# A change to a kernel

A Trainium2 kernel in raw Bass. Each change is traced through the code before it is run; then its result is given, and at the end why.

## The inputs

From the reference program:

~~~python
kernel_name = 'mk_sandwich_d1_jaxref_r8_614a85'
_drawn_inputs = setup_inputs
def setup_inputs(seed: int=0):
    np.random.seed(seed)
    _w = jnp.asarray
    def _L0_attn_setup():
        import jax, jax.numpy as jnp
        import numpy as np
        DIM = 128
        key = jax.random.key(seed)
        kx, kw = jax.random.split(key)
        x = jax.random.normal(kx, (4, 256, DIM), dtype=jnp.float32)
        W_qkv = jax.random.normal(kw, (3 * DIM, DIM), dtype=jnp.float32) * DIM ** (-0.5)
        return {'x': x, 'W_qkv': W_qkv}
    _L0_attn_in = _L0_attn_setup()
    def _L0_ffn_setup():
        import jax, jax.numpy as jnp
        import numpy as np
        D_IN, D_HID = (128, 512)
        def _ternary(key, shape):
            return jax.random.randint(key, shape, -1, 2).astype(jnp.float32)
        def _tlin(x, w, s):
            return jnp.einsum('bsi,oi->bso', x, w) * s
        key = jax.random.key(seed)
        ks = jax.random.split(key, 12)
        inv = lambda fan: 1.0 / np.sqrt(fan).astype(np.float32)
        return {'x': jax.random.normal(ks[0], (4, 256, D_IN), dtype=jnp.float32), 'w1_w': _ternary(ks[1], (D_HID, D_IN)), 'w1_s': jax.random.uniform(ks[2], (D_HID,), dtype=jnp.float32) * inv(D_IN), 'w2_w': _ternary(ks[3], (D_HID, D_IN)), 'w2_s': jax.random.uniform(ks[4], (D_HID,), dtype=jnp.float32) * inv(D_IN), 'h1_w': _ternary(ks[5], (D_HID, D_HID)), 'h1_s': jax.random.uniform(ks[6], (D_HID,), dtype=jnp.float32) * inv(D_HID), 'h2_w': _ternary(ks[7], (D_HID, D_HID)), 'h2_s': jax.random.uniform(ks[8], (D_HID,), dtype=jnp.float32) * inv(D_HID), 'w3_w': _ternary(ks[9], (D_IN, D_HID)), 'w3_s': jax.random.uniform(ks[10], (D_IN,), dtype=jnp.float32) * inv(D_HID)}
    _L0_ffn_in = _L0_ffn_setup()
    _d = {'L0_attn_x': _L0_attn_in['x'], 'L0_attn_W_qkv': _L0_attn_in['W_qkv'], 'L0_ffn_w1_w': _L0_ffn_in['w1_w'], 'L0_ffn_w1_s': _L0_ffn_in['w1_s'], 'L0_ffn_w2_w': _L0_ffn_in['w2_w'], 'L0_ffn_w2_s': _L0_ffn_in['w2_s'], 'L0_ffn_h1_w': _L0_ffn_in['h1_w'], 'L0_ffn_h1_s': _L0_ffn_in['h1_s'], 'L0_ffn_h2_w': _L0_ffn_in['h2_w'], 'L0_ffn_h2_s': _L0_ffn_in['h2_s'], 'L0_ffn_w3_w': _L0_ffn_in['w3_w'], 'L0_ffn_w3_s': _L0_ffn_in['w3_s']}
    _x0 = _d['L0_attn_x']
    _d['L0_attn_x'] = jax.random.normal(jax.random.fold_in(jax.random.key(seed), 1), (8, 256, 128), dtype=_x0.dtype)
    del _x0
    return _d
def setup_inputs(seed=0):
    import zlib
    import numpy as np
    out = dict(_drawn_inputs(seed))
    spreads = {}
    factors = {}
    for name, (base, spread) in spreads.items():
        noise = np.random.default_rng([zlib.crc32(name.encode()), seed]).standard_normal(out[name].shape)
        drawn = base * np.exp(spread * noise) if base else spread * noise
        out[name] = jnp.asarray(drawn.astype(out[name].dtype))
    for name, factor in factors.items():
        out[name] = (out[name] * factor).astype(out[name].dtype)
    return out
~~~

## The kernel

This version passes the check below. Parts that the changes do not touch are left out, as marked.

~~~python
from contextlib import ExitStack
import numpy as np
import concourse.bass as bass
from concourse import mybir
P = 128
BATCHES, SEQ, D = 8, 256, 128
HID = 512
TILES = BATCHES * SEQ // P
KT = HID // P
EPS = 1e-5
SCALE = float(D) ** -0.5
SIZES = (2, 4, 4, 4, 2)
BLOCKS = len(SIZES)
LAST = BLOCKS - 1
TB = max(SIZES)
TOK = TB * P
T0 = [sum(SIZES[:b]) for b in range(BLOCKS + 1)]
G0 = [t // 2 for t in T0]
def width(b):
    return SIZES[b] * P
def tiles(b):
    return slice(T0[b], T0[b + 1])
def batches(b):
    return range(SIZES[b] // 2)
S_W1, S_W2, S_H1, S_H2, S_W3 = 0, KT, 2 * KT, 3 * KT, 4 * KT
N_SCALES = 4 * KT + 1
def sandwich_kernel(nc, x, w_attn, w12, h1, h2, w3, scales, out):
    f32, f32r = mybir.dt.float32, mybir.dt.float32r
    ACT, ALU = mybir.ActivationFunctionType, mybir.AluOpType
    AX = mybir.AxisListType.X
# ... lines 31 to 33 left out
    with ctx:
        def sb(name, shape, dt=f32):
            return ctx.enter_context(nc.sbuf_tensor(name, shape, dt))
        def bank(name):
            return ctx.enter_context(nc.psum_tensor(name, [P, 512], f32))
        def sem(name):
            return ctx.enter_context(nc.semaphore(name))
# ... lines 41 to 60 left out
        LOW_PARTS = ((0, 3), (3, 6))
# ... lines 62 to 79 left out
        act_full = sb("act_full", [P, KT, TOK])
        a_hi = [sb(f"a{n}_hi", [P, KT, TOK], f32r) for n in (1, 2, 3)]
        a_lo = [sb(f"a{n}_lo", [P, KT, TOK], f32r) for n in (1, 2, 3)]
        yT = sb("yT", [P, TOK])
        F = [bank(f"F{i}") for i in range(4)]
        A = [bank(f"A{i}") for i in range(4)]
        class Lane:
            pass
        def attention_buffers(n):
            b = Lane()
            b.xn, b.probs = sb(f"xn_{n}", [P, TB, D]), sb(f"probs_{n}", [P, TB, SEQ])
            b.xT, b.gT, b.v = sb(f"xT_{n}", [P, TOK]), sb(f"gT_{n}", [P, TOK]), sb(f"v_{n}", [P, TOK])
            b.pT = sb(f"pT_{n}", [P, 2, TOK])
            return b
        half = TOK // 2
        borrowed, odd, even = Lane(), attention_buffers("odd"), attention_buffers("even")
        borrowed.xn = act_full[:, 1, 0:half].rearrange("p (t d) -> p t d", d=D)
        borrowed.probs = act_full[:, 2, :].rearrange("p (t m) -> p t m", m=SEQ)
        borrowed.xT, borrowed.gT = act_full[:, 0, 0:half], act_full[:, 0, half:TOK]
        borrowed.v, borrowed.pT = act_full[:, 1, half:TOK], act_full[:, 3:4, :]
        def up_banks(b, o):
            if b < LAST:
                return F[2 * (o % 2)], F[2 * (o % 2) + 1]
            return ((A[0], A[1]), (A[3], A[2]))[o % 2]
        def gated(b):
            return act_full if b < LAST else odd.pT[:, :, :].rearrange("p g (h t) -> p (g h) t", h=2)
        def full_of(n, b):
            return gated(b) if n == 0 else act_full
        class Banks:
            def __init__(self, xT, gT, v, scores, pT, o, x2T):
                self.xT, self.gT, self.v, self.scores, self.pT, self.o, self.x2T = xT, gT, v, scores, pT, o, x2T
        first_banks = Banks(F[0], F[1], F[2], (F[3],), (F[0],), F[1], F[3])
        third_banks = Banks(F[2], F[2], A[2], (A[2], A[2]), (A[3], A[1]), A[0], A[3])
        other_banks = Banks(A[1], A[1], A[2], (A[3], A[0]), (A[3], A[1]), A[0], A[3])
        def lane(b):
            return borrowed if b == 0 else (even, odd)[b % 2]
        def banks(b):
            return {0: first_banks, 2: third_banks}.get(b, other_banks)
        x_loaded = [sem(f"x_loaded{b}") for b in range(BLOCKS)]
        wa_loaded, w12_loaded, sc_loaded = sem("wa_loaded"), sem("w12_loaded"), sem("sc_loaded")
        h1_loaded, h2_loaded, w3_loaded = sem("h1_loaded"), sem("h2_loaded"), sem("w3_loaded")
        w12_rounded, h1_rounded, h2_rounded, w3_rounded = (
            sem("w12_rounded"), sem("h1_rounded"), sem("h2_rounded"), sem("w3_rounded"))
        warm_ready = sem("warm_ready")
        zeroed, ident_ready = sem("zeroed"), sem("ident_ready")
        qk_summed, qk_ready = sem("qk_summed"), sem("qk_ready")
        w3_diag_ready, w3_row_in_psum, w3_row_ready, w3_scaled_ready = (
            sem("w3_diag_ready"), sem("w3_row_in_psum"), sem("w3_row_ready"), sem("w3_scaled_ready"))
        low_by_act, low_by_dve, flags_in_psum, flags_ready = (
            sem("low_by_act"), sem("low_by_dve"), sem("flags_in_psum"), sem("flags_ready"))
        chain = sem("vector_chain")
        x1_shifted, y_centred = sem("x1_shifted"), sem("y_centred")
        var_ready = [sem(f"var_ready{i}") for i in range(4)]
        rstd_ready = [sem(f"rstd_ready{i}") for i in range(4)]
        xn_ready, xT_in_psum, gT_in_psum, v_in_psum = sem("xn_ready"), sem("xT_in_psum"), sem("gT_in_psum"), sem("v_in_psum")
        xT_by_act, gT_by_act, v_by_act, pT_by_act = sem("xT_by_act"), sem("gT_by_act"), sem("v_by_act"), sem("pT_by_act")
        xT_by_dve, gT_by_dve, v_by_dve, pT_by_dve = sem("xT_by_dve"), sem("gT_by_dve"), sem("v_by_dve"), sem("pT_by_dve")
        scores_ready, max_ready, probs_ready, sums_ready = sem("scores_ready"), sem("max_ready"), sem("probs_ready"), sem("sums_ready")
        pT_in_psum = sem("pT_in_psum")
        o_in_psum, x1_ready, xn2_ready = sem("o_in_psum"), sem("x1_ready"), sem("xn2_ready")
        x2T_in_psum, x2T_hi_ready, x2T_ready = sem("x2T_in_psum"), sem("x2T_hi_ready"), sem("x2T_ready")
        up_in_psum, silu_ready = sem("up_in_psum"), sem("silu_ready")
        h1_in_psum, h2_in_psum, yT_in_psum = sem("h1_in_psum"), sem("h2_in_psum"), sem("yT_in_psum")
        a_full = [sem(f"a{n}_full") for n in (1, 2, 3)]
        a_hi_ready = [sem(f"a{n}_hi_ready") for n in (1, 2, 3)]
        a_lo_pool = [sem(f"a{n}_lo_pool") for n in (1, 2, 3)]
        a_lo_dve = [sem(f"a{n}_lo_dve") for n in (1, 2, 3)]
        yT_ready, y_in_psum = sem("yT_ready"), sem("y_in_psum")
        y_shift_ready, yn_ready, out_ready, last_ready, out_stored = (
            sem("y_shift_ready"), sem("yn_ready"), sem("out_ready"), sem("last_ready"), sem("out_stored"))
        POOL_LO = ((0, 0, 0, 0, 0), (0, 0, 0, 0, 0), (0, 0, 0, 0, 0))
        A1, A2, A3 = range(3)
        def lo_done(n, b, o):
            on_pool = POOL_LO[n]
            if o < on_pool[b]:
                return a_lo_pool[n], sum(on_pool[:b]) + o + 1
            return a_lo_dve[n], KT * b - sum(on_pool[:b]) + o - on_pool[b] + 1
        LOW_ON_DVE = (0, 0, 1, 1, 1, 1)
        def low_half(n):
            if n < 1:
                raw, loaded = w12_raw[:, :], w12_loaded
            elif n < 3:
                raw, loaded = h1_raw[:, 2 * n - 2:2 * n, :].rearrange("p k o -> p (k o)"), h1_loaded
            elif n < 5:
                raw, loaded = h2_raw[:, 2 * n - 6:2 * n - 4, :].rearrange("p k o -> p (k o)"), h2_loaded
            else:
                raw, loaded = w3_raw[:, :], w3_loaded
            return raw.bitcast(mybir.dt.uint16).rearrange("p (n h) -> p n h", h=2)[:, :, 0], loaded
        XT, GT, V, PT = range(4)
        BY_DVE = ((0, 0, 0, 1, 1), (0, 0, 0, 1, 1), (0, 0, 0, 1, 1), (1, 1, 0, 1, 1, 1, 0, 1))
        BY = ((xT_by_act, xT_by_dve), (gT_by_act, gT_by_dve), (v_by_act, v_by_dve), (pT_by_act, pT_by_dve))
        def copied(kind, n):
            e = BY_DVE[kind][n]
            return BY[kind][e], sum(other == e for other in BY_DVE[kind][0:n + 1])
        def wait_copied(engine, kind, n):
            engine.wait_ge(*copied(kind, n))
        def xT_free(engine, b):
            if b > 2:
                engine.wait_ge(scores_ready, G0[b - 1])
                engine.wait_ge(v_in_psum, b - 1)
        def gT_free(engine, b):
            if b > 2:
                engine.wait_ge(scores_ready, G0[b - 1])
        def attended(engine, b):
            if b > 2:
                engine.wait_ge(o_in_psum, G0[b - 1])
        def last_bank(t):
            return (A[2], A[1], A[3], A[0])[t]
        def a_used(n, b):
            return ((h1_in_psum, KT * b), (h2_in_psum, KT * b), (yT_in_psum, b))[n]
        block = ctx.enter_context(nc.Block())
        @block.sync
        def _(sp):
            def load_x(b):
                sp.dma_start(xs[:, tiles(b), :].rearrange("p (g j) d -> p g (j d)", j=2),
                             x_view[:, G0[b]:G0[b + 1], :]).then_inc(x_loaded[b], 16)
            def store(b):
                sp.wait_ge(out_ready, b + 1)
                sp.dma_start(out_view[:, G0[b]:G0[b + 1], :],
                             outs[:, tiles(b), :].rearrange("p (g j) d -> p g (j d)", j=2)).then_inc(out_stored, 16)
            def store_last(t):
                g, j = G0[LAST] + t // 2, t % 2
                sp.wait_ge(last_ready, t + 1)
                sp.dma_start(out_view[:, g, j * D:(j + 1) * D], outs[:, T0[LAST] + t, :]).then_inc(out_stored, 16)
            load_x(0)
            sp.dma_start(wa_raw[:, :], w_attn).then_inc(wa_loaded, 16)
            load_x(1)
            sp.dma_start(sc[:, :], scales).then_inc(sc_loaded, 16)
            load_x(2)
            sp.dma_start(w12_raw[:, :], w12).then_inc(w12_loaded, 16)
            sp.dma_start(h1_raw[:, :, :], h1.rearrange("(k p) o -> p k o", p=P)).then_inc(h1_loaded, 16)
            sp.dma_start(h2_raw[:, :, :], h2.rearrange("(k p) o -> p k o", p=P)).then_inc(h2_loaded, 16)
            load_x(3)
            sp.dma_start(w3_raw[:, :], w3).then_inc(w3_loaded, 16)
            load_x(4)
            store(0)
            store(1)
            store(2)
            store(3)
            store_last(0)
            store_last(1)
            sp.wait_ge(out_stored, 16 * (LAST + SIZES[LAST]))
        @block.gpsimd
        def _(pool):
            nc.gpsimd.memset(warm[:, :], 0.0).then_inc(warm_ready, 1)
            nc.gpsimd.memset(ident[:, :], 0.0).then_inc(zeroed, 1)
            nc.gpsimd.memset(minus_half[:, :], -0.5).then_inc(zeroed, 1)
            nc.gpsimd.memset(ones[:, :], 1.0).then_inc(zeroed, 1)
            nc.gpsimd.memset(ones_sq[:, :], 1.0).then_inc(zeroed, 1)
            pool.wait_ge(zeroed, 4)
            nc.gpsimd.affine_select(out=ident[:, :], in_=ident[:, :], compare_op=ALU.not_equal, fill=1.0, base=0,
                                    pattern=[[-1, P]], channel_multiplier=1).then_inc(ident_ready, 1)
            def round_w12():
                nc.gpsimd.dma_start(w12_hi[:, :], w12).then_inc(w12_rounded, 16)
            def round_h1():
                nc.gpsimd.dma_start(h1_hi[:, :, :], h1.rearrange("(k p) o -> p k o", p=P)).then_inc(h1_rounded, 16)
            def round_h2():
                nc.gpsimd.dma_start(h2_hi[:, :, :], h2.rearrange("(k p) o -> p k o", p=P)).then_inc(h2_rounded, 16)
            def round_w3():
                nc.gpsimd.dma_start(w3_hi[:, :], w3).then_inc(w3_rounded, 16)
            def rsqrt(ln, b):
                pool.wait_ge(var_ready[ln], b + 1)
                nc.gpsimd.tensor_tensor(rstd[:, ln, tiles(b)], ve[:, ln, tiles(b)], minus_half[:, 0:SIZES[b]],
                                        ALU.pow).then_inc(rstd_ready[ln], 1)
            def rsqrt_last(t):
                n = T0[LAST] + t
                pool.wait_ge(var_ready[LN_Y], LAST + t + 1)
                nc.gpsimd.tensor_tensor(rstd[:, LN_Y, n:n + 1], ve[:, LN_Y, n:n + 1], minus_half[:, 0:1],
                                        ALU.pow).then_inc(rstd_ready[LN_Y], 1)
            def lo_part(n, b, o):
                c = slice(0, width(b))
                pool.wait_ge(a_hi_ready[n], KT * b + o + 1)
                pool.wait_ge(a_full[n], KT * b + o + 1)
                nc.gpsimd.tensor_tensor(a_lo[n][:, o, c], full_of(n, b)[:, o, c], a_hi[n][:, o, c].bitcast(f32),
                                        ALU.subtract).then_inc(a_lo_pool[n], 1)
            def last_add(b):
                pool.wait_ge(yn_ready, T0[b + 1])
                pool.wait_ge(x1_ready, b + 1)
                nc.gpsimd.tensor_tensor(outs[:, tiles(b), :], y_n[:, 0:SIZES[b], :], x1[:, tiles(b), :], ALU.add).then_inc(out_ready, 1)
            rsqrt(LN_X, 0)
            rsqrt(LN_X, 1)
            round_w12()
            rsqrt(LN_X, 2)
            round_h1()
            rsqrt(LN_O, 0)
            round_h2()
            rsqrt(LN_X1, 0)
            rsqrt(LN_O, 1)
            rsqrt(LN_X1, 1)
            round_w3()
            rsqrt(LN_X, 3)
            rsqrt(LN_O, 2)
            rsqrt(LN_Y, 0)
            rsqrt(LN_X1, 2)
            rsqrt(LN_X, 4)
            rsqrt(LN_O, 3)
            rsqrt(LN_Y, 1)
            last_add(0)
            rsqrt(LN_X1, 3)
            last_add(1)
            rsqrt(LN_O, 4)
            rsqrt(LN_Y, 2)
            rsqrt(LN_X1, 4)
            last_add(2)
            rsqrt(LN_Y, 3)
            last_add(3)
            rsqrt_last(0)
            rsqrt_last(1)
        @block.scalar
        def _(act):
            def hi_from_psum(dst, src, ready, n, done):
                act.wait_ge(ready, n)
                nc.scalar.activation(dst, src, ACT.Copy).then_inc(done, 1)
            def exps(b, g):
                act.wait_ge(max_ready, G0[b] + g + 1)
                if b > 2:
                    act.wait_ge(pT_in_psum, G0[b - 1])
                for j in range(2):
                    t = T0[b] + 2 * g + j
                    nc.scalar.activation(lane(b).probs[:, 2 * g + j, :], banks(b).scores[g][:, j * SEQ:(j + 1) * SEQ], ACT.Exp,
                                         bias=neg_max[:, t:t + 1], accum_out=sums[:, t:t + 1]).then_inc(probs_ready, 1)
            def xT_copy(b):
                c = slice(0, width(b))
                xT_free(act, b)
                hi_from_psum(lane(b).xT[:, c], banks(b).xT[:, c], xT_in_psum, b + 1, xT_by_act)
            def gT_copy(b):
                c = slice(0, width(b))
                gT_free(act, b)
                hi_from_psum(lane(b).gT[:, c], banks(b).gT[:, c], gT_in_psum, b + 1, gT_by_act)
            def v_copy(b):
                c = slice(0, width(b))
                attended(act, b)
                hi_from_psum(lane(b).v[:, c], banks(b).v[:, c], v_in_psum, b + 1, v_by_act)
            def pT_copy(b, g):
                attended(act, b)
                hi_from_psum(lane(b).pT[:, g, :], banks(b).pT[g][:, :], pT_in_psum, G0[b] + g + 1, pT_by_act)
            def x2T_high(b):
                c = slice(0, width(b))
                if b > 0:
                    act.wait_ge(up_in_psum, KT * b)
                hi_from_psum(x2T_hi[:, c], banks(b).x2T[:, c], x2T_in_psum, b + 1, x2T_hi_ready)
            def silu(b, o):
                c = slice(0, width(b))
                act.wait_ge(up_in_psum, KT * b + o + 1)
                if KT * b + o >= 2:
                    act.wait_ge(a_full[A1], KT * b + o - 1)
                if b == 0 and o == 0:
                    act.wait_ge(sc_loaded, 16)
                nc.scalar.activation(silu1[:, o % 2, c], up_banks(b, o)[0][:, c], ACT.Silu,
                                     scale=sc[:, S_W1 + o:S_W1 + o + 1]).then_inc(silu_ready, 1)
            def gelu(n, b, o):
                c = slice(0, width(b))
                s = (S_H1, S_H2)[n - 1] + o
                act.wait_ge((h1_in_psum, h2_in_psum)[n - 1], KT * b + o + 1)
                if n == A2 and b == LAST:
                    act.wait_ge(*lo_done(A3, b - 1, o))
                else:
                    act.wait_ge(*lo_done(n - 1, b, o))
                nc.scalar.activation(act_full[:, o, c], F[o][:, c], ACT.Gelu, scale=sc[:, s:s + 1]).then_inc(a_full[n], 1)
            def gelu_high(n, b, o):
                c = slice(0, width(b))
                s = (S_H1, S_H2)[n - 1] + o
                act.wait_ge((h1_in_psum, h2_in_psum)[n - 1], KT * b + o + 1)
                if b > 0:
                    act.wait_ge(*a_used(n, b))
                nc.scalar.activation(a_hi[n][:, o, c], F[o][:, c], ACT.Gelu, scale=sc[:, s:s + 1]).then_inc(a_hi_ready[n], 1)
            def scaled_yT(b):
                c = slice(0, width(b))
                act.wait_ge(yT_in_psum, b + 1)
                if b > 0:
                    act.wait_ge(y_in_psum, b)
                nc.scalar.activation(yT[:, c], A[2][:, c], ACT.Copy, scale=sc[:, S_W3:S_W3 + 1]).then_inc(yT_ready, 1)
            def y_normalised(b):
                act.wait_ge(y_shift_ready, b + 1)
                if b > 0:
                    act.wait_ge(out_ready, b)
                for t in range(SIZES[b]):
                    n = T0[b] + t
                    nc.scalar.activation(y_n[:, t, :], A[2][:, t * D:(t + 1) * D], ACT.Identity,
                                         bias=y_shift[:, n:n + 1], scale=rstd[:, LN_Y, n:n + 1]).then_inc(yn_ready, 1)
            def low_sum(n):
                half_words, loaded = low_half(n)
                act.wait_ge(loaded, 16)
                before = sum(not dve_has for dve_has in LOW_ON_DVE[0:n])
                if before > 0:
                    act.wait_ge(low_by_act, before)
                columns = KT * D if n == 5 else 2 * HID
                nc.scalar.activation(low_bits[:, 0:columns], half_words, ACT.Copy,
                                     accum_out=low_sums[:, n:n + 1]).then_inc(low_by_act, 1)
            def qk_copy():
                act.wait_ge(qk_summed, 1)
                nc.scalar.activation(qk[:, :], F[3][:, 0:D], ACT.Copy, scale=SCALE).then_inc(qk_ready, 1)
# ... lines 372 to 433 left out
            gelu(A3, 1, 3)
            silu(2, 0)
            silu(2, 1)
            exps(3, 0)
            exps(3, 1)
            silu(2, 2)
            pT_copy(3, 1)
            silu(2, 3)
            scaled_yT(1)
            gelu_high(A2, 2, 0)
            gelu_high(A2, 2, 1)
            gelu(A2, 2, 0)
            gelu(A2, 2, 1)
            gelu_high(A2, 2, 2)
            gelu(A2, 2, 2)
            gelu_high(A2, 2, 3)
            gelu(A2, 2, 3)
            y_normalised(1)
            gelu_high(A3, 2, 0)
            gelu_high(A3, 2, 1)
            gelu(A3, 2, 0)
            gelu(A3, 2, 1)
            x2T_high(3)
            gelu_high(A3, 2, 2)
            gelu(A3, 2, 2)
            gelu_high(A3, 2, 3)
            gelu(A3, 2, 3)
            silu(3, 0)
            silu(3, 1)
            exps(4, 0)
            silu(3, 2)
            scaled_yT(2)
            silu(3, 3)
            gelu_high(A2, 3, 0)
            gelu_high(A2, 3, 1)
            gelu(A2, 3, 0)
            gelu(A2, 3, 1)
            gelu_high(A2, 3, 2)
            gelu(A2, 3, 2)
            y_normalised(2)
            gelu_high(A2, 3, 3)
            x2T_high(4)
            gelu(A2, 3, 3)
            silu(4, 0)
            silu(4, 1)
            silu(4, 2)
            silu(4, 3)
            gelu_high(A3, 3, 0)
            gelu(A3, 3, 0)
            gelu_high(A3, 3, 1)
            gelu(A3, 3, 1)
            gelu_high(A3, 3, 2)
            gelu_high(A3, 3, 3)
            gelu(A3, 3, 2)
            gelu(A3, 3, 3)
            gelu_high(A2, 4, 0)
            gelu_high(A2, 4, 1)
            gelu(A2, 4, 0)
            gelu(A2, 4, 1)
            scaled_yT(3)
            gelu_high(A2, 4, 2)
            gelu(A2, 4, 2)
            gelu_high(A2, 4, 3)
            gelu(A2, 4, 3)
            gelu(A3, 4, 0)
            gelu(A3, 4, 1)
            y_normalised(3)
            gelu(A3, 4, 2)
            gelu(A3, 4, 3)
        @block.vector
        def _(dve):
            links = [0]
            def link(ins):
                links[0] += 1
                ins.then_inc(chain, 1)
                dve.wait_ge(chain, links[0])
            def lo_from(dst, full, hi, hi_sem, n, done):
                dve.wait_ge(hi_sem, n)
                nc.vector.tensor_tensor(dst, full, hi.bitcast(f32), ALU.subtract).then_inc(done, 1)
            def statistics(b, ln, tile):
                for t in range(SIZES[b]):
                    last = nc.vector.bn_stats(stats[:, ln, T0[b] + t, :], tile(t))
                link(last)
                for t in range(SIZES[b]):
                    last = nc.vector.bn_aggr(mv[:, ln, T0[b] + t, :], stats[:, ln, T0[b] + t, :])
                link(last)
            def variance(b, ln):
                nc.vector.tensor_scalar(ve[:, ln, tiles(b)], mv[:, ln, tiles(b), 1], EPS, None, ALU.add).then_inc(var_ready[ln], 1)
            def normalise(b, ln, src, dst, done):
                dve.wait_ge(rstd_ready[ln], b + 1)
                for t in range(SIZES[b]):
                    n = T0[b] + t
                    nc.vector.tensor_scalar(dst[:, t, :], src[:, n, :], mv[:, ln, n, 0:1], rstd[:, ln, n:n + 1],
                                            ALU.subtract, ALU.mult).then_inc(done, 1)
            def x_statistics(b):
                dve.wait_ge(x_loaded[b], 16)
                statistics(b, LN_X, lambda t: xs[:, T0[b] + t, :])
                variance(b, LN_X)
            def x_normalised(b):
                if b > 2:
                    dve.wait_ge(xT_in_psum, b - 1)
                normalise(b, LN_X, xs, lane(b).xn, xn_ready)
            def copy_from_psum(dst, src, ready, n, done):
                dve.wait_ge(ready, n)
                nc.vector.tensor_copy(dst, src).then_inc(done, 1)
            def xT_copy(b):
                c = slice(0, width(b))
                xT_free(dve, b)
                copy_from_psum(lane(b).xT[:, c], banks(b).xT[:, c], xT_in_psum, b + 1, xT_by_dve)
            def gT_copy(b):
                c = slice(0, width(b))
                gT_free(dve, b)
                copy_from_psum(lane(b).gT[:, c], banks(b).gT[:, c], gT_in_psum, b + 1, gT_by_dve)
            def v_copy(b):
                c = slice(0, width(b))
                attended(dve, b)
                copy_from_psum(lane(b).v[:, c], banks(b).v[:, c], v_in_psum, b + 1, v_by_dve)
            def pT_copy(b, g):
                attended(dve, b)
                copy_from_psum(lane(b).pT[:, g, :], banks(b).pT[g][:, :], pT_in_psum, G0[b] + g + 1, pT_by_dve)
            def maxima(b, g):
                t = T0[b] + 2 * g
                dve.wait_ge(scores_ready, G0[b] + g + 1)
                nc.vector.tensor_reduce(neg_max[:, t:t + 2], banks(b).scores[g][:, :].rearrange("p (j m) -> p j m", j=2),
                                        AX, ALU.max, negate=True).then_inc(max_ready, 1)
            def squared_sums(b):
                dve.wait_ge(probs_ready, T0[b + 1])
                s = sums[:, tiles(b)]
                nc.vector.scalar_tensor_tensor(eps_s2[:, tiles(b)], s, EPS, s, ALU.mult, ALU.mult).then_inc(sums_ready, 1)
            def attention_out(b):
                dve.wait_ge(o_in_psum, G0[b + 1])
                statistics(b, LN_O, lambda t: banks(b).o[:, t * D:(t + 1) * D])
                dve.wait_ge(sums_ready, b + 1)
                nc.vector.tensor_tensor(ve[:, LN_O, tiles(b)], mv[:, LN_O, tiles(b), 1], eps_s2[:, tiles(b)], ALU.add).then_inc(var_ready[LN_O], 1)
            def x1_block(b):
                dve.wait_ge(rstd_ready[LN_O], b + 1)
                for t in range(SIZES[b]):
                    n = T0[b] + t
                    last = nc.vector.scalar_tensor_tensor(x1[:, n, :], banks(b).o[:, t * D:(t + 1) * D], rstd[:, LN_O, n:n + 1],
                                                          xs[:, n, :], ALU.mult, ALU.add)
                last.then_inc(x1_ready, 1)
                nc.vector.tensor_tensor(o_shift[:, tiles(b)], mv[:, LN_O, tiles(b), 0], rstd[:, LN_O, tiles(b)], ALU.mult)
                dve.wait_ge(x1_ready, b + 1)
                statistics(b, LN_X1, lambda t: x1[:, T0[b] + t, :])
                variance(b, LN_X1)
            def x1_normalised(b):
                if b > 0:
                    dve.wait_ge(x2T_in_psum, b)
                normalise(b, LN_X1, x1, xn2, xn2_ready)
            def x2T_low(b):
                c = slice(0, width(b))
                lo_from(x2T_lo[:, c], banks(b).x2T[:, c], x2T_hi[:, c], x2T_hi_ready, b + 1, x2T_ready)
            def gate(b, o):
                c = slice(0, width(b))
                dve.wait_ge(silu_ready, KT * b + o + 1)
                if b == LAST:
                    attended(dve, LAST + 1)
                elif b > 0:
                    dve.wait_ge(*lo_done(A3, b - 1, o))
                nc.vector.scalar_tensor_tensor(gated(b)[:, o, c], up_banks(b, o)[1][:, c], sc[:, S_W2 + o:S_W2 + o + 1],
                                               silu1[:, o % 2, c], ALU.mult, ALU.mult).then_inc(a_full[A1], 1)
            def high(n, b, o):
                c = slice(0, width(b))
                if b > 0 and o == 0:
                    dve.wait_ge(*a_used(n, b))
                dve.wait_ge(a_full[n], KT * b + o + 1)
                nc.vector.tensor_copy(a_hi[n][:, o, c], full_of(n, b)[:, o, c]).then_inc(a_hi_ready[n], 1)
            def low(n, b, o):
                c = slice(0, width(b))
                dve.wait_ge(a_full[n], KT * b + o + 1)
                lo_from(a_lo[n][:, o, c], full_of(n, b)[:, o, c], a_hi[n][:, o, c], a_hi_ready[n], KT * b + o + 1, a_lo_dve[n])
            def y_statistics(b):
                dve.wait_ge(y_in_psum, b + 1)
                statistics(b, LN_Y, lambda t: A[2][:, t * D:(t + 1) * D])
                variance(b, LN_Y)
            def y_shifts(b):
                dve.wait_ge(rstd_ready[LN_Y], b + 1)
                link(nc.vector.tensor_tensor(y_scaled[:, tiles(b)], mv[:, LN_Y, tiles(b), 0], rstd[:, LN_Y, tiles(b)], ALU.mult))
                nc.vector.scalar_tensor_tensor(y_shift[:, tiles(b)], y_scaled[:, tiles(b)], -1.0, o_shift[:, tiles(b)],
                                               ALU.mult, ALU.subtract).then_inc(y_shift_ready, 1)
            def shift_x1(b):
                for t in range(T0[b], T0[b + 1]):
                    nc.vector.tensor_scalar(x1[:, t, :], x1[:, t, :], o_shift[:, t:t + 1], None, ALU.subtract).then_inc(x1_shifted, 1)
            def w3_scale():
                dve.wait_ge(w3_loaded, 16)
                dve.wait_ge(w3_row_ready, 1)
                nc.vector.tensor_tensor(w3_scaled[:, :].rearrange("p (k d) -> p k d", d=D), w3_raw[:, :].rearrange("p (k d) -> p k d", d=D),
                                        w3_row[:, :].unsqueeze(1).to_broadcast([P, KT, D]), ALU.mult).then_inc(w3_scaled_ready, 1)
            def last_statistics(t):
                n = T0[LAST] + t
                dve.wait_ge(y_in_psum, LAST + t + 1)
                link(nc.vector.bn_stats(stats[:, LN_Y, n, :], last_bank(t)[:, 0:D]))
                link(nc.vector.bn_aggr(mv[:, LN_Y, n, :], stats[:, LN_Y, n, :]))
                nc.vector.tensor_scalar(ve[:, LN_Y, n:n + 1], mv[:, LN_Y, n, 1:2], EPS, None, ALU.add).then_inc(var_ready[LN_Y], 1)
            def last_centred(t):
                n = T0[LAST] + t
                nc.vector.tensor_scalar(outs[:, n, :], last_bank(t)[:, 0:D], mv[:, LN_Y, n, 0:1], None, ALU.subtract).then_inc(y_centred, 1)
            def last_out(t):
                n = T0[LAST] + t
                dve.wait_ge(rstd_ready[LN_Y], LAST + t + 1)
                dve.wait_ge(y_centred, t + 1)
                dve.wait_ge(x1_shifted, t + 1)
                nc.vector.scalar_tensor_tensor(outs[:, n, :], outs[:, n, :], rstd[:, LN_Y, n:n + 1], x1[:, n, :],
                                               ALU.mult, ALU.add).then_inc(last_ready, 1)
            def low_sum(n):
                half_words, loaded = low_half(n)
                dve.wait_ge(loaded, 16)
                before = sum(LOW_ON_DVE[0:n])
                if before > 0:
                    dve.wait_ge(low_by_dve, before)
                pairs = (KT * D if n == 5 else 2 * HID) // 2
                nc.vector.scalar_tensor_tensor(low_pairs[:, 0:pairs], half_words[:, 0:pairs], 0.0, half_words[:, pairs:2 * pairs],
                                               ALU.add, ALU.max, accum_out=low_sums[:, n:n + 1]).then_inc(low_by_dve, 1)
            def copy_flags(group):
                dve.wait_ge(flags_in_psum, group + 1)
                first, end = LOW_PARTS[group]
                nc.vector.tensor_reduce(flags[0:1, group:group + 1], (F[1], A[1])[group][0:1, 0:end - first], AX, ALU.max).then_inc(flags_ready, 1)
            def w3_diagonal():
                dve.wait_ge(sc_loaded, 16)
                dve.wait_ge(ident_ready, 1)
                nc.vector.tensor_scalar(w3_diag[:, :], ident[:, :], sc[:, S_W3:S_W3 + 1], None, ALU.mult).then_inc(w3_diag_ready, 1)
            def w3_row_copy():
                dve.wait_ge(w3_row_in_psum, 1)
                nc.vector.tensor_copy(w3_row[:, :], A[3][:, 0:D]).then_inc(w3_row_ready, 1)
            x_statistics(0)
            x_normalised(0)
# ... lines 660 to 681 left out
            gate(0, 1)
            high(A1, 0, 0)
            high(A1, 0, 1)
            low_sum(5)
            low(A1, 0, 0)
            gate(0, 2)
            low(A1, 0, 1)
            high(A1, 0, 2)
            maxima(2, 0)
            low(A1, 0, 2)
            attention_out(1)
            gate(0, 3)
            copy_flags(1)
            high(A1, 0, 3)
            low(A1, 0, 3)
            x1_block(1)
# ... lines 698 to 710 left out
            gate(1, 1)
            high(A1, 1, 0)
            high(A1, 1, 1)
            low(A3, 0, 2)
            low(A1, 1, 0)
# ... lines 716 to 719 left out
            gate(1, 3)
            high(A1, 1, 2)
            squared_sums(2)
            high(A1, 1, 3)
            low(A1, 1, 2)
            low(A1, 1, 3)
# ... lines 726 to 746 left out
            x_normalised(4)
            high(A1, 2, 0)
            gate(2, 1)
            pT_copy(3, 0)
            low(A1, 2, 0)
            high(A1, 2, 1)
            gate(2, 2)
            high(A1, 2, 2)
            low(A1, 2, 1)
            gate(2, 3)
            low(A1, 2, 2)
            squared_sums(3)
            high(A1, 2, 3)
            attention_out(3)
            low(A1, 2, 3)
# ... lines 762 to 765 left out
            xT_copy(4)
            low(A2, 2, 2)
            low(A2, 2, 3)
            y_shifts(1)
            x1_normalised(3)
            low(A3, 2, 0)
            low(A3, 2, 1)
            x2T_low(3)
            low(A3, 2, 2)
            gT_copy(4)
            v_copy(4)
            low(A3, 2, 3)
            gate(3, 0)
            maxima(4, 0)
            gate(3, 1)
            high(A1, 3, 0)
            high(A1, 3, 1)
            low(A1, 3, 0)
            low(A1, 3, 1)
            pT_copy(4, 0)
            gate(3, 2)
            squared_sums(4)
            high(A1, 3, 2)
            attention_out(4)
            gate(3, 3)
            low(A1, 3, 2)
            high(A1, 3, 3)
            low(A1, 3, 3)
            y_statistics(2)
            x1_block(4)
            y_shifts(2)
            low(A2, 3, 0)
            x1_normalised(4)
            low(A2, 3, 1)
            low(A2, 3, 2)
            x2T_low(4)
            low(A2, 3, 3)
            gate(4, 0)
            gate(4, 1)
            gate(4, 2)
            gate(4, 3)
            high(A1, 4, 0)
            high(A1, 4, 1)
            low(A1, 4, 0)
            high(A1, 4, 2)
            low(A1, 4, 1)
            shift_x1(4)
            low(A3, 3, 0)
            low(A1, 4, 2)
            high(A1, 4, 3)
            low(A1, 4, 3)
            low(A3, 3, 1)
            low(A3, 3, 2)
            low(A3, 3, 3)
            w3_scale()
            low(A2, 4, 0)
            low(A2, 4, 1)
            y_statistics(3)
            low(A2, 4, 2)
            low(A2, 4, 3)
            y_shifts(3)
            last_statistics(0)
            last_statistics(1)
            last_centred(0)
            last_centred(1)
            last_out(0)
            last_out(1)
        @block.tensor
        def _(pe):
            flag = {}
            def sum_flags(group):
                if group == 0:
                    pe.wait_ge(x1_ready, 1)
                else:
                    wait_copied(pe, PT, G0[2] - 1)
                parts = range(*LOW_PARTS[group])
                on_dve = sum(LOW_ON_DVE[0:parts[-1] + 1])
                if on_dve > 0:
                    pe.wait_ge(low_by_dve, on_dve)
                if on_dve < parts[-1] + 1:
                    pe.wait_ge(low_by_act, parts[-1] + 1 - on_dve)
                nc.tensor.matmul((F[1], A[1])[group][0:1, 0:len(parts)], ones[:, :], low_sums[:, parts[0]:parts[-1] + 1],
                                 start=True, stop=True).then_inc(flags_in_psum, 1)
            def read_flag(group):
                pe.wait_ge(flags_ready, group + 1)
                flag[group] = pe.value_load(flags[0:1, group:group + 1].bitcast(mybir.dt.int32))
            def x_transposes(b):
                if b == 2:
                    wait_copied(pe, V, 0)
                elif b > 2:
                    if SIZES[b - 1] == 4:
                        wait_copied(pe, PT, G0[b] - 1)
                    if b == 3:
                        pe.wait_ge(flags_ready, 2)
                    else:
                        wait_copied(pe, GT, b - 1)
                for t in range(SIZES[b]):
                    pe.wait_ge(xn_ready, T0[b] + t + 1)
                    last = nc.tensor.transpose(banks(b).xT[:, t * P:(t + 1) * P], lane(b).xn[:, t, :], ident[:, :])
                last.then_inc(xT_in_psum, 1)
            def g_projection(b):
                c = slice(0, width(b))
                wait_copied(pe, XT, b)
                if b == 0:
                    pe.wait_ge(qk_ready, 1)
                nc.tensor.matmul(banks(b).gT[:, c], qk[:, :], lane(b).xT[:, c], start=True, stop=True).then_inc(gT_in_psum, 1)
            def v_projection(b):
                wait_copied(pe, XT, b)
                if b == 0:
                    pe.wait_ge(wa_loaded, 16)
                if b > 1:
                    wait_copied(pe, V, b - 1)
                if b > 2:
                    pe.wait_ge(yn_ready, T0[b - 2])
                for t in range(SIZES[b]):
                    c = slice(t * P, (t + 1) * P)
                    last = nc.tensor.matmul(banks(b).v[:, c], lane(b).xT[:, c], wv, start=True, stop=True)
                last.then_inc(v_in_psum, 1)
# ... lines 884 to 930 left out
            def x2_transposes(b):
                for t in range(SIZES[b]):
                    pe.wait_ge(xn2_ready, T0[b] + t + 1)
                    last = nc.tensor.transpose(banks(b).x2T[:, t * P:(t + 1) * P], xn2[:, t, :], ident[:, :])
                last.then_inc(x2T_in_psum, 1)
            def slow_branch(n, groups, lo_again):
                with pe.If(flag[n] != 0):
                    for out, terms in groups:
                        for k, (_, w_raw, x_hi, _) in enumerate(terms):
                            nc.tensor.matmul(out, w_raw, x_hi.bitcast(f32), start=(k == 0), stop=False, skip_group_check=True)
                        for k, (w_hi, _, _, x_lo) in enumerate(terms[:lo_again]):
                            nc.tensor.matmul(out, w_hi, x_lo, start=False, stop=False, skip_group_check=True)
            def up(b, o):
# ... lines 944 to 949 left out
                if o >= 2:
                    pe.wait_ge(a_full[A1], KT * b + o - 1)
                elif b == LAST:
                    pe.wait_ge(yn_ready, T0[b - 1])
                elif b > 0:
                    pe.wait_ge(a_full[A3], KT * (b - 1) + 2 * o + 2)
                groups = []
                for m in range(2):
                    c = slice(m * HID + o * P, m * HID + (o + 1) * P)
                    groups.append((up_banks(b, o)[m][:, w], [(w12_hi[:, c], w12_raw[:, c], x2T_hi[:, w], x2T_lo[:, w])]))
                for bank, ((w_hi, _, x_hi, _),) in groups:
                    nc.tensor.matmul(bank, w_hi, x_hi, start=True, stop=False)
                slow_branch(0, groups, 0)
                for bank, ((w_hi, _, _, x_lo),) in groups:
                    last = nc.tensor.matmul(bank, w_hi, x_lo, start=False, stop=True)
                last.then_inc(up_in_psum, 1)
            def groups_of(n, b, slices):
                w = slice(0, width(b))
                if n == A3:
                    return [(A[2][:, w], [(w3_hi[:, k * D:(k + 1) * D], w3_raw[:, k * D:(k + 1) * D], a_hi[A3][:, k, w], a_lo[A3][:, k, w])
                                          for k in range(KT)])]
                w_hi, w_raw = ((h1_hi, h1_raw), (h2_hi, h2_raw))[n]
                groups = []
                for o in slices:
                    c = slice(o * P, (o + 1) * P)
                    groups.append((F[o][:, w], [(w_hi[:, k, c], w_raw[:, k, c], a_hi[n][:, k, w], a_lo[n][:, k, w]) for k in range(KT)]))
                return groups
            def bank_free(n, b, slices):
                if n == A1:
                    for o in slices:
                        if b == LAST:
                            pe.wait_ge(a_full[A3], KT * (b - 1) + o + 1)
                        else:
                            pe.wait_ge(a_full[A1], KT * b + 3 + o // 2)
                elif n == A2:
                    for o in slices:
                        pe.wait_ge(a_full[A2], KT * b + o + 1)
                else:
                    wait_copied(pe, V, min(b + 2, BLOCKS - 1))
                    if b == 0 and SIZES[2] == 4:
                        pe.wait_ge(probs_ready, T0[3])
                    if b > 0:
                        pe.wait_ge(yn_ready, T0[b])
                    if b == LAST - 1:
                        pe.wait_ge(a_full[A1], KT * LAST + KT)
            def high_terms(n, b, groups, ks):
                for k in ks:
                    pe.wait_ge(a_hi_ready[n], KT * b + k + 1)
                    if b == 0 and k == 0:
                        pe.wait_ge((h1_rounded, h2_rounded, w3_rounded)[n], 16)
                    for out, terms in groups:
                        nc.tensor.matmul(out, terms[k][0], terms[k][2], start=(k == 0), stop=False)
            def low_terms(n, b, groups, ks):
                last = []
                for k in ks:
                    pe.wait_ge(*lo_done(n, b, k))
                    last = [nc.tensor.matmul(out, terms[k][0], terms[k][3], start=False, stop=(k == KT - 1)) for out, terms in groups]
                return last
            def begin(n, b, slices, early):
                groups = groups_of(n, b, slices)
                bank_free(n, b, slices)
                high_terms(n, b, groups, range(early))
                low_terms(n, b, groups, range(early))
            def end(n, b, slices, early):
                groups = groups_of(n, b, slices)
                if early == 0:
                    bank_free(n, b, slices)
                high_terms(n, b, groups, range(early, KT))
                slow_branch((0, 1, 1)[n], groups, early)
                for last in low_terms(n, b, groups, range(early, KT)):
                    last.then_inc((h1_in_psum, h2_in_psum, yT_in_psum)[n], 1)
            def last_down(t, k):
                pe.wait_ge(a_full[A3], KT * LAST + k + 1)
                if k == 0 and t == 0:
                    pe.wait_ge(w3_scaled_ready, 1)
                    pe.wait_ge(yn_ready, T0[LAST])
                elif k == 0:
                    wait_copied(pe, GT, LAST)
                    if SIZES[LAST - 1] == 4:
                        wait_copied(pe, PT, G0[LAST] - 1)
                last = nc.tensor.matmul(last_bank(t)[:, 0:D], act_full[:, k, t * P:(t + 1) * P], w3_scaled[:, k * D:(k + 1) * D],
                                        start=(k == 0), stop=(k == KT - 1))
                if k == KT - 1:
                    last.then_inc(y_in_psum, 1)
            def w3_broadcast():
                pe.wait_ge(w3_diag_ready, 1)
                nc.tensor.matmul(A[3][:, 0:D], ones_sq[:, :], w3_diag[:, :], start=True, stop=True).then_inc(w3_row_in_psum, 1)
            def y_transposes(b):
                pe.wait_ge(yT_ready, b + 1)
                for t in range(SIZES[b]):
                    last = nc.tensor.transpose(A[2][:, t * P:(t + 1) * P], yT[:, t * P:(t + 1) * P], ident[:, :])
                last.then_inc(y_in_psum, 1)
            def keep_warm(bank, n):
                for _ in range(n):
                    nc.tensor.matmul(bank[:, 0:256], warm[:, 0:P], warm[:, 0:256], start=True, stop=True)
            def qk_product():
                pe.wait_ge(wa_loaded, 16)
                nc.tensor.matmul(F[3][:, 0:D], wa_raw[:, 0:D], wa_raw[:, D:2 * D], start=True, stop=True).then_inc(qk_summed, 1)
# ... lines 1048 to 1183 left out
def kernel(**inputs):
# ... lines 1185 to 1199 left out
    args = [nc.dram_tensor(name, v.shape, mybir.dt.from_np(v.dtype), kind="ExternalInput").ap() for name, v in arrays.items()]
    out = nc.dram_tensor("out", (BATCHES, SEQ, D), mybir.dt.float32, kind="ExternalOutput").ap()
    sandwich_kernel(nc, *args, out)
    result = run_bass_kernel_spmd(nc, [arrays], core_ids=[0])
    return result.results[0]["out"]
~~~

## The check

Each version is built for the chip and then run in the instruction-level simulator with its race detector on. The run must end, and the outputs must be finite and agree with the reference within bounds. A version can fail by a data race, a semaphore race, a deadlock, NaN or inf, wrong values, a read of memory that it has not written, or a refusal by the build. The simulator fills memory that was never written with NaN and refuses most reads of bytes that still belong to an earlier tile.

## Change 1, to the kernel above

~~~diff
--- before.py
+++ after.py
@@ -142,6 +142,7 @@
         h1_in_psum, h2_in_psum, yT_in_psum = sem("h1_in_psum"), sem("h2_in_psum"), sem("yT_in_psum")
         a_full = [sem(f"a{n}_full") for n in (1, 2, 3)]
         a_hi_ready = [sem(f"a{n}_hi_ready") for n in (1, 2, 3)]
+        third_cast = sem("third_layer_cast")
         a_lo_pool = [sem(f"a{n}_lo_pool") for n in (1, 2, 3)]
         a_lo_dve = [sem(f"a{n}_lo_dve") for n in (1, 2, 3)]
         yT_ready, y_in_psum = sem("yT_ready"), sem("y_in_psum")
@@ -154,6 +155,13 @@
             if o < on_pool[b]:
                 return a_lo_pool[n], sum(on_pool[:b]) + o + 1
             return a_lo_dve[n], KT * b - sum(on_pool[:b]) + o - on_pool[b] + 1
+        CAST_SLICES = 1
+        def hi_done(n, b, o):
+            if n < A3 or b < LAST - 1:
+                return a_hi_ready[n], KT * b + o + 1
+            if o < CAST_SLICES:
+                return third_cast, o + 1
+            return a_hi_ready[A3], KT * b + o + 1 - CAST_SLICES
         LOW_ON_DVE = (0, 0, 1, 1, 1, 1)
         def low_half(n):
             if n < 1:
@@ -248,7 +256,7 @@
                                         ALU.pow).then_inc(rstd_ready[LN_Y], 1)
             def lo_part(n, b, o):
                 c = slice(0, width(b))
-                pool.wait_ge(a_hi_ready[n], KT * b + o + 1)
+                pool.wait_ge(*hi_done(n, b, o))
                 pool.wait_ge(a_full[n], KT * b + o + 1)
                 nc.gpsimd.tensor_tensor(a_lo[n][:, o, c], full_of(n, b)[:, o, c], a_hi[n][:, o, c].bitcast(f32),
                                         ALU.subtract).then_inc(a_lo_pool[n], 1)
@@ -478,7 +486,6 @@
             silu(4, 1)
             silu(4, 2)
             silu(4, 3)
-            gelu_high(A3, 3, 0)
             gelu(A3, 3, 0)
             gelu_high(A3, 3, 1)
             gelu(A3, 3, 1)
@@ -597,11 +604,11 @@
                 if b > 0 and o == 0:
                     dve.wait_ge(*a_used(n, b))
                 dve.wait_ge(a_full[n], KT * b + o + 1)
-                nc.vector.tensor_copy(a_hi[n][:, o, c], full_of(n, b)[:, o, c]).then_inc(a_hi_ready[n], 1)
+                nc.vector.tensor_copy(a_hi[n][:, o, c], full_of(n, b)[:, o, c]).then_inc(hi_done(n, b, o)[0], 1)
             def low(n, b, o):
                 c = slice(0, width(b))
                 dve.wait_ge(a_full[n], KT * b + o + 1)
-                lo_from(a_lo[n][:, o, c], full_of(n, b)[:, o, c], a_hi[n][:, o, c], a_hi_ready[n], KT * b + o + 1, a_lo_dve[n])
+                lo_from(a_lo[n][:, o, c], full_of(n, b)[:, o, c], a_hi[n][:, o, c], *hi_done(n, b, o), a_lo_dve[n])
             def y_statistics(b):
                 dve.wait_ge(y_in_psum, b + 1)
                 statistics(b, LN_Y, lambda t: A[2][:, t * D:(t + 1) * D])
@@ -810,6 +817,7 @@
             high(A1, 4, 2)
             low(A1, 4, 1)
             shift_x1(4)
+            high(A3, 3, 0)
             low(A3, 3, 0)
             low(A1, 4, 2)
             high(A1, 4, 3)
@@ -994,7 +1002,7 @@
                         pe.wait_ge(a_full[A1], KT * LAST + KT)
             def high_terms(n, b, groups, ks):
                 for k in ks:
-                    pe.wait_ge(a_hi_ready[n], KT * b + k + 1)
+                    pe.wait_ge(*hi_done(n, b, k))
                     if b == 0 and k == 0:
                         pe.wait_ge((h1_rounded, h2_rounded, w3_rounded)[n], 16)
                     for out, terms in groups:
~~~

### Trace

1. The hunks in order.
 - Semaphores: adds `third_cast`.
 - After `lo_done`: adds `CAST_SLICES = 1` and `hi_done(n, b, o)`, which returns a semaphore and a value.
 - Pool `lo_part`: its high wait goes through `hi_done`.
 - Scalar list: `gelu_high(A3, 3, 0)` goes. It wrote `a_hi[A3][:, 0, 0:512]` from `F[0]`.
 - Vector `high`: increments `hi_done(n, b, o)[0]`. Vector `low`: passes `*hi_done(n, b, o)` to `lo_from`.
 - Vector list: `high(A3, 3, 0)` is added between `shift_x1(4)` and `low(A3, 3, 0)`. It reads `act_full[:, 0, 0:512]` and writes `a_hi[A3][:, 0, 0:512]`.
 - Tensor `high_terms`: waits on `hi_done(n, b, k)`.

2. New names. `A1, A2, A3 = range(3)` stands above `lo_done`, so `A3` is 2 when `hi_done` runs. `LAST` is 4 and `KT` is 4. In `lo_from(dst, full, hi, hi_sem, n, done)` the starred pair fills `hi_sem` and `n`, and `a_lo_dve[n]` fills `done`. The printed allocations come to 86 semaphores. Even with the new one the printed total is far below the 256 of the chip.

3. Values of `hi_done`. For A1 at (3, 0), `n < A3` gives `a_hi_ready[A1]`, 13, as before. For A3 at (0, 0) it gives 1, and at (2, 3) it gives 12. For A3 at b = 3: o = 0 gives `third_cast`, 1; o = 1 gives 12 + 2 - 1 = 13; o = 2 gives 14; o = 3 gives 15. The old values were 13, 14, 15 and 16.

4. Do the increments match? Blocks 0 to 2 supply 12 for A3. Block 2 shows its four `gelu_high(A3, 2, o)`. Blocks 0 and 1 are partly in left-out lines, but `hi_done` sends every b below 3 to the old semaphore with the old number, so their count is unchanged. Then the scalar list issues `gelu_high(A3, 3, 1)`, `(3, 2)`, `(3, 3)`, each with `.then_inc(a_hi_ready[n], 1)`, giving 13, 14, 15 in slice order. ScalarE is strict FIFO, and no vector call increments this semaphore in block 3. `third_cast` has exactly one increment, from `high(A3, 3, 0)`. Value 1 cannot be met by anything else, so the counts agree.

5. Does anything still wait for 16 on `a_hi_ready[A3]`? The printed waits on it are in `lo_part`, `low` and `high_terms`, all rewritten. `lo_part` is unused, since `POOL_LO` is all zeros. `last_down` for block 4 waits on `a_full[A3]` and reads `act_full` itself, so A3 at b = 4 has no high part. The tensor engine's call list lies in left-out lines, but its helpers `begin` and `end` take the high wait from `high_terms`.

6. Waits that left with `gelu_high(A3, 3, 0)`: `h2_in_psum` at 13 and `a_used(A3, 3)`, which is `yT_in_psum` at 3. The next scalar instruction, `gelu(A3, 3, 0)`, carries its own `h2_in_psum` wait at 4 * 3 + 0 + 1 = 13. Did it lean on `yT_in_psum`? It writes `act_full[:, 0, c]`, not `a_hi`. Earlier readers of that slice in block 3 are `high(A1, 3, 0)`, `low(A1, 3, 0)` and `low(A2, 3, 0)`. It waits for `lo_done(A2, 3, 0)`, `a_lo_dve[A2]` at 13, the last of those readers. The vector queue has the two A1 accesses before it, and the A2 work depends through `h1_in_psum` on matmuls that waited for their completion. The following `gelu_high(A3, 3, 1)` makes the `yT_in_psum` wait for itself.

7. New write to `a_hi[A3][:, 0, :]`. Old readers are the tensor engine's block 2 down matmuls and `low(A3, 2, 0)`. In `high`, `b > 0 and o == 0` holds, so `dve.wait_ge(*a_used(n, b))` waits for `yT_in_psum` at 3. That increment sits on the last matmul of block 2's down product, and matmuls complete in program order. Those matmuls themselves waited for `a_lo_dve[A3]` through 12 and `a_hi_ready[A3]` through 12. So the old vector read and the old scalar write had finished as well. The change of writer from scalar to vector is ordered by the same wait.

8. New read of `act_full[:, 0, 0:512]`. The writer is `gelu(A3, 3, 0)`, which brings `a_full[A3]` to 13: twelve for earlier blocks, then one. `high` waits `a_full[n]` at 4 * 3 + 0 + 1 = 13. The next overwriter of the slice is `gelu(A2, 4, 0)`. Could it run before the new copy has read? It takes the branch `n == A2 and b == LAST` and waits for `lo_done(A3, 3, 0)`, `a_lo_dve[A3]` at 13. That increment comes from `low(A3, 3, 0)`, whose `lo_from` waits for `third_cast` at 1 before issuing. The copy is therefore complete before the increment. `gate(4, 0)` does not touch the slice, as `gated(4)` is a view of `odd.pT`.

9. Read after write on VectorE. The Trainium skill's VectorE page says the pipeline drain does not make a same-engine read-after-write safe, and that a semaphore removes the stale read. `low(A3, 3, 0)` directly follows `high(A3, 3, 0)` and reads `a_hi[A3][:, 0, c]`. It waits on `third_cast`, which is attached to the copy itself, so the needed semaphore is present. On the other side, `shift_x1(4)` touches `x1` and `o_shift` only.

10. The tensor engine's reads. `high_terms(A3, 3, ..., k = 0)` waits for `third_cast` at 1; k = 1, 2, 3 wait for 13, 14, 15. `low_terms` waits for `a_lo_dve[A3]` at 13 to 16, unchanged. The slow branch reads `x_hi` for every k only after both `high_terms` ranges have been issued behind their waits. No operand is read unguarded.

11. Bank `F[0]`. Formerly two scalar reads, now one. Block 4's A1 product overwrites it after `a_full[A3]` reaches 12 + 0 + 1 = 13, incremented by `gelu(A3, 3, 0)`, the one remaining reader. The vector copy reads SBUF rather than the bank, so no PSUM pair is added.

12. Can the new vector waits block the queue for ever? `yT_in_psum` at 3: the earlier `y_statistics(2)` on the same queue already needed `y_in_psum` at 3, which needs `yT_ready` at 3, which needs `yT_in_psum` at 3. It is met on arrival. `a_full[A3]` at 13 was already demanded by the `low(A3, 3, 0)` now one place later. On the scalar side `gelu(A3, 3, 0)` needs `h2_in_psum` 13 and `a_lo_dve[A2]` 13; `low(A2, 3, 0)` stands well before the new call, and the old `gelu_high` needed the same h2 product. No scalar instruction before `gelu(A3, 3, 0)` gains a wait. Later, `gelu(A2, 4, 0)` waits for `low(A3, 3, 0)`, while `high(A3, 3, 0)` waits only for an earlier scalar instruction. The graph gains no edge that points backwards.

13. Legality and values. The copy goes from fp32 SBUF to float32r SBUF on VectorE, the same form as `high(A1, 3, 0)`, with shape [128, 512] on both sides and slice 0 in range. The value copied is the gelu with the same scale `S_H2 + 0` that the removed activation computed, then rounded to float32r. `low` subtracts precisely this `a_hi` from the same `act_full`, so high plus low still recovers the activation. Any difference in rounding is compensated by the low part.

14. Weighing. The counts shift consistently by one, the copy has producer, reuse and consumer waits, and the schedule adds no cycle. The riskiest new access is the vector read of `act_full[:, 0, :]` against `gelu(A2, 4, 0)`; `act.wait_ge(*lo_done(A3, b - 1, o))` closes it, because `low` itself waits for `third_cast`. What remains is a user of `a_hi_ready[A3]` in left-out lines, which nothing printed suggests. The forecast is that the version passes.

Verdict before the run: it passes the check (chance of passing: 95 in 100).

### Result

The version passed the check. It also gave the right result on a Trainium2 chip.

## Why change 1 passed

A near version failed with a semaphore race:

~~~text
SemaphoreRace: DVE (I-1137) waits for semaphore $172 a3_hi_ready >= 13, which can be met by Activation (I-468) (incremented it to 13) and also by DVE (I-1134) (incremented it to 14): on hardware the wait may pass after either.
~~~

From that version to this one (the hunks that bear on the fault; one other is left out):

~~~diff
--- before.py
+++ after.py
@@ -143,4 +143,5 @@
         a_full = [sem(f"a{n}_full") for n in (1, 2, 3)]
         a_hi_ready = [sem(f"a{n}_hi_ready") for n in (1, 2, 3)]
+        third_cast = sem("third_layer_cast")
         a_lo_pool = [sem(f"a{n}_lo_pool") for n in (1, 2, 3)]
         a_lo_dve = [sem(f"a{n}_lo_dve") for n in (1, 2, 3)]
@@ -155,4 +156,11 @@
                 return a_lo_pool[n], sum(on_pool[:b]) + o + 1
             return a_lo_dve[n], KT * b - sum(on_pool[:b]) + o - on_pool[b] + 1
+        CAST_SLICES = 1
+        def hi_done(n, b, o):
+            if n < A3 or b < LAST - 1:
+                return a_hi_ready[n], KT * b + o + 1
+            if o < CAST_SLICES:
+                return third_cast, o + 1
+            return a_hi_ready[A3], KT * b + o + 1 - CAST_SLICES
         LOW_ON_DVE = (0, 0, 1, 1, 1, 1)
         def low_half(n):
@@ -480,4 +488,5 @@
             silu(4, 3)
             gelu(A3, 3, 0)
+            gelu_high(A3, 3, 1)
             gelu(A3, 3, 1)
             gelu_high(A3, 3, 2)
@@ -596,9 +605,9 @@
                     dve.wait_ge(*a_used(n, b))
                 dve.wait_ge(a_full[n], KT * b + o + 1)
-                nc.vector.tensor_copy(a_hi[n][:, o, c], full_of(n, b)[:, o, c]).then_inc(a_hi_ready[n], 1)
+                nc.vector.tensor_copy(a_hi[n][:, o, c], full_of(n, b)[:, o, c]).then_inc(hi_done(n, b, o)[0], 1)
             def low(n, b, o):
                 c = slice(0, width(b))
                 dve.wait_ge(a_full[n], KT * b + o + 1)
-                lo_from(a_lo[n][:, o, c], full_of(n, b)[:, o, c], a_hi[n][:, o, c], a_hi_ready[n], KT * b + o + 1, a_lo_dve[n])
+                lo_from(a_lo[n][:, o, c], full_of(n, b)[:, o, c], a_hi[n][:, o, c], *hi_done(n, b, o), a_lo_dve[n])
             def y_statistics(b):
                 dve.wait_ge(y_in_psum, b + 1)
@@ -814,5 +823,4 @@
             high(A1, 4, 3)
             low(A1, 4, 3)
-            high(A3, 3, 1)
             low(A3, 3, 1)
             low(A3, 3, 2)
@@ -995,5 +1003,5 @@
             def high_terms(n, b, groups, ks):
                 for k in ks:
-                    pe.wait_ge(a_hi_ready[n], KT * b + k + 1)
+                    pe.wait_ge(*hi_done(n, b, k))
                     if b == 0 and k == 0:
                         pe.wait_ge((h1_rounded, h2_rounded, w3_rounded)[n], 16)
~~~

The pass hangs on who increments `a_hi_ready[A3]`. The vector copy of slice 0 and the scalar `gelu_high(A3, 3, 1)` run on two engines with nothing ordering their increments. If they shared one counter, the value 13 would not say which slice had been written.

`if o < CAST_SLICES: return third_cast, o + 1` keeps it right. Slice 0 alone raises `third_cast` to 1. The scalar engine alone raises `a_hi_ready[A3]` to 13, 14 and 15, and `low`, `high_terms` and `lo_part` all use the same mapping.

In the near version `high` still incremented `a_hi_ready[n]`, and slices 0 and 1 were both copied by the vector engine beside the scalar `gelu_high(A3, 3, 2)`. The message shows exactly this: DVE I-1137 waits for `a3_hi_ready >= 13`, which Activation I-468 met in that run while DVE I-1134 brought 14. Likely I-468 is `gelu_high(A3, 3, 2)`, I-1134 the copy of slice 0 and I-1137 `low(A3, 3, 0)`, which could then read a slice not yet copied.

The deciding rule, that a wait must not be satisfiable by either of two unordered increments, comes from the message. Reuse of `a_hi[A3]` slice 0 stays guarded by `a_used(A3, 3)`, and `act_full` slice 0 by `lo_done(A3, 3, 0)` before `gelu(A2, 4, 0)`.

The trace in hindsight. The forecast was right. Step 4 decided it: one increment for `third_cast`, and only scalar increments 13, 14, 15 on the old semaphore in block 3. Steps 3, 7, 8 and 9 recount correctly: waits at 13, 14, 15, `yT_in_psum` at 3, `a_full[A3]` at 13, and a semaphore between the copy and `low`. The total of 86 semaphores also recounts. Step 4 rested on left-out lines for the increments of blocks 0 and 1, and step 5 for the tensor engine's call list and for any other user of `a_hi_ready[A3]`. The pass settles that no such user breaks the counts in the simulator; the correct chip result agrees with it.

To carry over. When one slice's producer moves to another engine, check that its completion no longer shares a counter with increments from the old engine that a wait on that counter does not count and that are ordered neither after that wait nor after the increments which the wait counts, and recount every wait on both semaphores, slice by slice.
